# A change to a kernel

A Trainium2 kernel in raw Bass. Each change is traced through the code before it is run; then its result is given, and at the end why.

## The inputs

From the reference program:

~~~python
kernel_name = 'mk_decoder_postln_d1_seqx_r4_51a430'
~~~

The reference program's inputs, by name, type and shape:

~~~text
x: float32 [4, 1024, 256]
ctx_1024: float32 [4, 154, 256]
L0_attn_W_in: float32 [1024, 256]
L0_attn_conv_w: float32 [512, 1, 4]
L0_attn_conv_b: float32 [512]
L0_attn_W_x: float32 [33, 512]
L0_attn_A_log: float32 [512, 16]
L0_attn_D_param: float32 [512]
L0_attn_W_dt: float32 [512, 1]
L0_attn_b_dt: float32 [512]
L0_attn_W_out: float32 [256, 512]
L0_xattn_Wq: float32 [256, 16, 16]
L0_xattn_Wk: float32 [256, 16, 16]
L0_xattn_Wv: float32 [256, 16, 16]
L0_xattn_bq: float32 [16, 16]
L0_xattn_bk: float32 [16, 16]
L0_xattn_bv: float32 [16, 16]
L0_xattn_Wo: float32 [16, 16, 256]
L0_xattn_bo: float32 [256]
L0_ffn_gate_W: float32 [256, 4]
L0_ffn_gate_b: float32 [4]
L0_ffn_W1: float32 [4, 256, 256]
L0_ffn_b1: float32 [4, 256]
L0_ffn_g1: float32 [4, 256]
L0_ffn_be1: float32 [4, 256]
L0_ffn_W2: float32 [4, 256, 256]
L0_ffn_b2: float32 [4, 256]
L0_ffn_g2: float32 [4, 256]
L0_ffn_be2: float32 [4, 256]
~~~

## The kernel

This version passes the check below. Parts that the changes do not touch are left out, as marked.

~~~python
import concourse.bass as bass
from concourse import mybir
from contextlib import ExitStack
import math
import numpy as np
F32 = mybir.dt.float32
BF16 = mybir.dt.bfloat16
ALU = mybir.AluOpType
ACT = mybir.ActivationFunctionType
AX = mybir.AxisListType
P = 128
BATCH, L, DM = 4, 1024, 256
DI, NS, TAPS = 512, 16, 4
CT = DI // P
# ... lines 15 to 17 left out
TC = 256
HALO = TAPS - 1
CPB = L // TC
NCH = BATCH * CPB
CTT = TC // P
PARTS = 3
BC = 2 * NS
PROJ = PARTS * BC + 1
LN_EPS = 1e-5
PAR = {"A_log": (0, NS), "conv_w": (64, TAPS), "conv_b": (80, 1), "D": (84, 1), "W_dt": (88, 1), "b_dt": (92, 1)}
MASKS = 96
PAR_COLS = 98
NL = L // HALF
NH, HD, S = 16, 16, 154
BLK = 32
HG = P // BLK
G = NH // HG
# ... lines 35 to 38 left out
def mamba_block(nc, x, xT, w_in, w_x, w_out, par, ident_sb, ident, sel_bc, sel_p, bc_dram, x1, ahead, s_ahead, ps, early, late, shared,
                w, ctxT):
    with ExitStack() as ctx:
        def sb(name, shape, dt=F32):
            return ctx.enter_context(nc.sbuf_tensor(name, shape, dt))
        def sem(name):
            return ctx.enter_context(nc.semaphore(name))
# ... lines 46 to 51 stand in the diff
        USERS = [(n, h) for n in range(NS) for h in range(2)]
        EMIT = []
        for n in range(NS):
            if n in KEPT:
# ... lines 56 to 58 left out
        w_ssm, diag_w, xi, w_gate, xT_sb, w_x_sb = (early[n] for n in ("w_ssm", "diag_w", "xi", "w_gate", "xT", "w_x"))
        dt_sb, u_sb, c_bc = (early[n] for n in ("dt", "u", "c_bc"))
# ... lines 61 to 63 left out
        ones = sb("ones", [1, P])
# ... lines 65 to 70 left out
        xs = sb("xs", [P, 2, CT, TC])
        gate = sb("gate", [P, 2, CTT, DI])
        relu = sb("relu", [P, CT, TC])
# ... lines 74 to 86 left out
        yg = sb("yg", [P, CTT, DI])
        y_sb = sb("y_sb", [P, CTT, DI])
# ... lines 89 to 92 left out
        squares = relu[:, 0, :]
# ... lines 94 to 99 left out
        b_ps = [ps[:, k, :] for k in range(2)]
        bu_ps = [ps[:, 2 + k, :] for k in range(3)]
        y_ps = ps[:, 5:5 + CTT, :].rearrange("p a n -> p (a n)")
        w_ps = ps[:, 7, :]
        def col(name, j, k=0):
            first, per = PAR[name]
            return par_sb[:, first + j * per + k:first + j * per + k + 1]
        s_in_w = sem("s_in_w")
        s_ident = sem("s_ident")
        s_xi = sem("s_xi")
        s_xic = sem("s_xic")
        s_halo = sem("s_halo")
        s_v = sem("s_v")
# ... lines 113 to 118 stand in the diff
        s_cb = [[sem(f"s_cb{q}{h}") for h in range(2)] for q in range(2)]
        s_x1 = [sem(f"s_x1{q}") for q in range(2)]
        s_cst = sem("s_cst")
        s_par = sem("s_par")
        s_in = sem("s_in")
        s_xc = sem("s_xc")
        s_zc = sem("s_zc")
# ... lines 126 to 132 left out
        s_abs = sem("s_abs")
        s_sp = sem("s_sp")
        s_dt = sem("s_dt")
        s_u = sem("s_u")
# ... lines 137 to 160 left out
        s_ones = sem("s_ones")
# ... lines 162 to 169 left out
        def at(i, per, more=0):
            b, r = i
            return r * per + more if b is None else b * (CPB * per) + (r * per + more)
# ... lines 173 to 178 left out
        def bu_bank(i, n, h):
            return bu_ps[at(i, len(USERS), USERS.index((n, h))) % 3]
# ... lines 181 to 187 left out
        def is_first(i):
            return i[0] is None and i[1] == 0
# ... lines 190 to 200 left out
        def _(sp):
# ... lines 202 to 208 left out
            def load_c(k):
# ... lines 210 to 214 left out
                if not is_first(k):
# ... lines 216 to 223 left out
            def turn(i, prepare, finish, settle):
                k = shift(i, 1)
                if i[0] is not None or i[1] + 2 < NCH:
                    sp.wait_ge(s_in, at(i, 4, 4))
# ... lines 228 to 234 left out
                if i[1] == NCH - 2:
                    sp.wait_ge(s_in, 4 * NCH)
# ... lines 237 to 255 left out
            for dst, src in ahead:
                sp.dma_start(dst, src).then_inc(s_ahead, 16)
# ... lines 258 to 264 left out
        def _(pe):
            def in_proj(k, pair):
                q = k[1] % 2
                if pair == 0:
                    pe.wait_ge(s_xT[q], loads(k))
                    if not is_first(k):
                        pe.wait_ge(s_abs, at(k, 2 * CT, 0))
                        pe.wait_ge(s_r, at(k, CTT, 0))
                else:
                    pe.wait_ge(s_xic, at(k, 2, 1))
# ... lines 275 to 279 left out
                last.then_inc(s_xi, 1)
            def conv(k, pair):
                first = k[1] % CPB == 0
                if pair == 0:
                    pe.wait_ge(s_xic, at(k, 2, 2))
                    if not first:
                        pe.wait_ge(s_halo, k[1] - k[1] // CPB)
                else:
                    pe.wait_ge(s_xc, at(k, CT, 2))
# ... lines 289 to 295 left out
                last.then_inc(s_in, 1)
            def z_tile(k, t):
                if t == 0:
                    pe.wait_ge(s_xc, at(k, CT, CT))
                else:
                    pe.wait_ge(s_zc, at(k, CTT, t))
# ... lines 302 to 304 left out
                last.then_inc(s_in, 1)
            def project(k):
                pe.wait_ge(s_silu, at(k, 1, 1))
                pe.wait_ge(s_zc, at(k, CTT, CTT))
# ... lines 309 to 316 left out
            def y_back(k, t):
                if t == 0:
                    more = k[0] is not None or k[1] + 2 < NCH
                    pe.wait_ge(s_y, at(k, 16, 48))
                    pe.wait_ge(s_abs, at(k, 2 * CT, 6 * CT) if more else 2 * CT * NCH)
# ... lines 322 to 355 left out
            def add_state(i, n):
                if n == 0:
                    pe.wait_ge(s_y, at(i, 16, 32))
                if n == SKIP_AT:
                    for t in range(CTT):
                        for j in range(CT):
                            nc.tensor.matmul(y_ps[:, t * DI + j * P:t * DI + (j + 1) * P],
                                             xs[:, i[1] % 2, j, t * P:(t + 1) * P], diag_D[:, j, :],
                                             start=False, stop=False, skip_group_check=True)
                pe.wait_ge(s_sc, at(i, NS, RING + n + 1))
                for t in range(CTT):
                    for j in range(CT):
                        last = nc.tensor.matmul(y_ps[:, t * DI + j * P:t * DI + (j + 1) * P],
                                                state_c[:, n % RING, j, t * P:(t + 1) * P], ident_sb[:, :],
                                                start=n == 0 and j == 0, stop=n == NS - 1, is_transpose=True,
                                                skip_group_check=True)
                last.then_inc(s_sum, 1)
            def context(u):
# ... lines 374 to 379 left out
                for t in range(TT // 2):
                    last = nc.tensor.matmul(w_ps[:, t * P:(t + 1) * P], stage[:, half * (TT // 2) + t, c * P:(c + 1) * P],
                                            ident_sb[:, :], start=t == 0, stop=True, is_transpose=True, skip_group_check=True)
                last.then_inc(s_xt, 1)
            def keys(h):
                if h == 0:
                    pe.wait_ge(s_ahead, len(ahead) * 16)
                    pe.wait_ge(s_ctx, 16)
                    pe.wait_ge(s_abs, 2 * CT * NCH)
                else:
                    pe.wait_ge(s_r, CTT * NCH)
                for e in range(2):
                    g = 2 * h + e
                    for c in range(KT):
                        last = nc.tensor.matmul(w_ps[:, e * TC:e * TC + S], w["wk"][:, c, g * P:(g + 1) * P], ctx_sb[:, c, :],
# ... lines 395 to 408 left out
            def values(rem):
                if not rem:
                    pe.wait_ge(s_ones, 1)
                    pe.wait_ge(s_xtc, NL * KT)
                    for c in range(KT):
                        nc.tensor.matmul(w_ps[:, :], ctx_sb[:, c, 0:SM], w["wv"][:, c, :], start=c == 0, stop=False)
                    nc.tensor.matmul(w_ps[:, :], ones[0:1, 0:SM], w["bv"][0:1, :], start=False, stop=True).then_inc(s_kv, 1)
                    return
                pe.wait_ge(s_kvc, 2)
                for j in range(HG):
                    dst = w_ps[BLK * j:BLK * j + SR, 0:P].rearrange("p (g c) -> p g c", c=BLK)
# ... lines 420 to 422 left out
                    last = nc.tensor.matmul(dst, ones[0:1, 0:SR], mine(w["bv"][0:1, :]), start=False, stop=True)
                last.then_inc(s_kv, 1)
            def round_max(r):
# ... lines 426 to 428 left out
                elif r < TOP - 1:
                    pe.wait_ge(s_max, r)
                elif r == TOP - 1:
# ... lines 432 to 434 left out
                elif r == TOP + 1:
                    pe.wait_ge(s_max, r)
                elif r == TOP + 2:
# ... lines 438 to 441 left out
                t, pair = r // 2, 2 * (r % 2)
                for m in range(2):
                    for j in range(HG):
                        rows = slice(BLK * j, BLK * (j + 1))
                        last = nc.tensor.matmul(ps[:, base + j, m * S:(m + 1) * S], qT[rows, pair + m, t * P:(t + 1) * P],
                                                kT[rows, pair + m, :], start=True, stop=True)
# ... lines 448 to 454 left out
            def turn(i, prepare, finish, settle):
# ... lines 456 to 472 left out
                for n in range(NS):
                    if n + 2 < NS:
                        b_row(i, n + 2)
                    elif prepare:
# ... lines 477 to 479 left out
                    elif finish:
                        add_state(last, NS + n - LAG)
                    for place, what in work:
                        if place == n:
# ... lines 484 to 489 stand in the diff
                for e in range(2):
                    j = 2 * pair + e
                    for c in range(KT):
# ... lines 493 to 508 stand in the diff
                last = nc.tensor.matmul(w_ps[0:PROJ, 0:TC], w_x_sb[:, j, :], xs[:, 0, j, :], start=j == 0, stop=j == CT - 1)
            last.then_inc(s_proj, 1)
            pe.wait_ge(s_projc, 1)
            nc.tensor.matmul(bu_ps[2][:, 0:TC], sel_p_sb[:, :], proj[:, 0, :], start=True, stop=True)
            nc.tensor.matmul(y_ps[:, 0:TC], sel_p_sb[:, :], proj[:, 0, :], start=True, stop=True).then_inc(s_step, 1)
            pe.wait_ge(s_gate_w, 16)
            pe.wait_ge(s_projc, 2)
            for t, dst in ((0, w_ps[:, :]), (1, y_ps[:, DI:2 * DI])):
                for c in range(KT):
                    last = nc.tensor.matmul(dst, xT_sb[:, 0, c, t * P:(t + 1) * P], w_gate[:, c, :],
                                            start=c == 0, stop=c == KT - 1)
                last.then_inc(s_in, 1)
# ... lines 521 to 526 stand in the diff
            turns(pe, turn)
            last = (None, NCH - 1)
            add_state(last, NS - 3)
            round_max(0)
# ... lines 531 to 549 left out
        def _(act):
            def take_xi(k, pair):
                if pair == 0 and k[1]:
                    act.wait_ge(s_in, at(k, 4, -2))
                    if k[1] % CPB:
                        nc.scalar.activation(xi[:, :, 0:HALO], xi[:, :, TC:TC + HALO], ACT.Copy).then_inc(s_halo, 1)
                        act.wait_ge(s_halo, k[1] - k[1] // CPB)
                act.wait_ge(s_xi, at(k, 2, pair + 1))
                nc.scalar.activation(xi[:, 2 * pair:2 * pair + 2, HALO:HALO + TC],
                                     w_ps[:, :].rearrange("p (j n) -> p j n", j=2), ACT.Copy).then_inc(s_xic, 1)
            def take_conv(k, h):
                act.wait_ge(s_in, at(k, 4, h + 1))
                if h == 0 and (k[0] is not None or k[1] >= 2):
                    act.wait_ge(s_sum, at(k, NS, RING + 2 - 2 * NS))
                for e in range(2):
                    j = 2 * h + e
                    nc.scalar.activation(xs[:, k[1] % 2, j, :], w_ps[:, e * TC:(e + 1) * TC], ACT.Identity,
                                         bias=col("conv_b", j)).then_inc(s_xc, 1)
            def take_z(k):
                act.wait_ge(s_in, at(k, 4, 3))
                nc.scalar.activation(zc[:, :], w_ps[:, :], ACT.Copy).then_inc(s_zc, 1)
            def silus(k):
                q = k[1] % 2
                nc.scalar.preload_act_table_set("silu_and_others")
                act.wait_ge(s_xc, at(k, CT, CT))
                nc.scalar.activation(xs[:, q, :, :], xs[:, q, :, :], ACT.Silu).then_inc(s_silu, 1)
                act.wait_ge(s_in, at(k, 4, 2 + CTT))
                act.wait_ge(s_y, at(k, 16, 16))
                nc.scalar.activation(gate[:, q, 1, :], w_ps[:, :], ACT.Silu).then_inc(s_zc, 1)
                if k[1] == 1:
                    nc.scalar.activation(gate[:, 0, :, :], gate[:, 0, :, :], ACT.Silu).then_inc(s_gate, 1)
                act.wait_ge(s_zc, at(k, CTT, 1))
                nc.scalar.activation(gate[:, q, 0, :], zc[:, :], ACT.Silu).then_inc(s_gate, 1)
                nc.scalar.preload_act_table_set("natural_log_exp_and_others")
            def copies(k):
                act.wait_ge(s_proj, at(k, 1, 1))
                nc.scalar.activation(proj[:, k[1] % 2, :], w_ps[0:PROJ, 0:TC], ACT.Copy).then_inc(s_projc, 1)
                nc.scalar.activation(lead[:, :], w_ps[0:PARTS * BC, 0:TC], ACT.Identity,
                                     scale=par_sb[0:PARTS * BC, MASKS:MASKS + 1]).then_inc(s_projc, 1)
            def first_decay(k):
                act.wait_ge(s_arg, at(k, 1, 1))
                nc.scalar.activation(first_dA[:, k[1] % 2, :, :], first_dA[:, k[1] % 2, :, :], ACT.Exp).then_inc(s_dA, 1)
            def next_lead(k):
                act.wait_ge(s_split, at(k, 2, 1))
                nc.scalar.activation(lead[:, :], rest[:, :], ACT.Identity,
                                     scale=par_sb[0:PARTS * BC, MASKS + 1:MASKS + 2]).then_inc(s_lead, 1)
            def terms(k, j):
                if j == 0:
                    act.wait_ge(s_step, at(k, 1, 1))
                nc.scalar.activation(dt_sb[:, k[1] % 2, j, :], w_ps[:, 0:TC], ACT.Abs,
                                     scale=col("W_dt", j), bias=col("b_dt", j)).then_inc(s_abs, 1)
                nc.scalar.activation(relu[:, j, :], w_ps[:, 0:TC], ACT.Relu,
                                     scale=col("W_dt", j), bias=col("b_dt", j)).then_inc(s_abs, 1)
            def softplus(k):
                d = dt_sb[:, k[1] % 2, :, :]
                act.wait_ge(s_abs, at(k, 2 * CT, 2 * CT))
                nc.scalar.activation(d, d, ACT.Exp, scale=-1.0).then_inc(s_sp, 1)
                act.wait_ge(s_sp, at(k, 2, 1))
                nc.scalar.activation(d, d, ACT.Ln, bias=1.0).then_inc(s_sp, 1)
            def take_y_back(k, t):
                act.wait_ge(s_yb, at(k, CTT, t + 1))
                nc.scalar.activation(y_sb[:, t, :], w_ps[:, :], ACT.Copy).then_inc(s_yc, 1)
            def take_sum(k, t):
                act.wait_ge(s_out, at(k, CTT, t + 1))
                nc.scalar.activation(res[:, k[1] % 2, t, :], w_ps[:, 0:DM], ACT.Copy,
                                     accum_out=total[:, t:t + 1]).then_inc(s_r, 1)
            def spreads(k):
                act.wait_ge(s_mv, at(k, 1, 1))
                for t in range(CTT):
                    if k[1] or t:
                        act.wait_ge(s_st, at(k, CTT, t))
                    nc.scalar.activation(squares, res[:, k[1] % 2, t, :], ACT.Square, bias=mean[:, t:t + 1],
                                         accum_out=spread[:, t:t + 1]).then_inc(s_st, 1)
            def normalise(k):
                act.wait_ge(s_nw, at(k, 6, 6))
                for t in range(CTT):
                    tile = res[:, k[1] % 2, t, :]
                    nc.scalar.activation(tile, tile, ACT.Identity, scale=rstd[:, t:t + 1],
                                         bias=shift_sb[:, t:t + 1]).then_inc(s_norm, 1)
            def guess(k):
                act.wait_ge(s_nw, at(k, 6, 1))
                nc.scalar.activation(lnv[:, :], var[:, :], ACT.Ln).then_inc(s_ln, 1)
                act.wait_ge(s_ln, at(k, 2, 1))
                nc.scalar.activation(rstd[:, :], lnv[:, :], ACT.Exp, scale=-0.5).then_inc(s_ln, 1)
# ... lines 634 to 645 stand in the diff
                    psum_decay(i, n - 1)
            def psum_decay(i, n):
                for h in range(2):
                    act.wait_ge(s_scan, bu_free(i, n, h))
                    bank = bu_bank(i, n, h)[:, :].rearrange("p (j n) -> p j n", j=2)
                    nc.scalar.activation(bank[:, :, 0], zeros[:, :], ACT.Copy)
                    for e in range(2):
                        j = 2 * h + e
                        nc.scalar.activation(bank[:, e, 1:], dt_sb[:, i[1] % 2, j, 1:], ACT.Exp,
                                             scale=negA[:, j * NS + n:j * NS + n + 1]).then_inc(s_decay, 1)
            def take_context(u):
                half, c = u // KT, u % KT
                act.wait_ge(s_xt, u + 1)
                nc.scalar.activation(x1T[:, c, half * HALF:(half + 1) * HALF], w_ps[:, :], ACT.Copy).then_inc(s_xtc, 1)
            def take_keys(h):
# ... lines 661 to 664 left out
                for e in range(2):
                    g = 2 * h + e
                    nc.scalar.activation(kT[:, g, :], w_ps[:, e * TC:e * TC + S], ACT.Identity,
                                         bias=w["bqk"][:, G + g:G + g + 1]).then_inc(s_kp, 1)
            def spare_keys():
                act.wait_ge(s_kp, G)
                act.wait_ge(s_clear, 1)
                for j in range(HG):
                    rows = slice(BLK * j, BLK * (j + 1))
                    nc.scalar.activation(kTr[rows, :, BLK * j:BLK * j + SR], kT[rows, :, SM:S], ACT.Copy).then_inc(s_kvc, 1)
            def take_values(rem):
                act.wait_ge(s_kv, 3 if rem else 2)
                if not rem:
                    nc.scalar.activation(v_sb[:, :, :].rearrange("p h c -> p (h c)"), w_ps[:, :], ACT.Copy).then_inc(s_kvc, 2)
                    return
                act.wait_ge(s_clear, 2)
                for j in range(HG):
                    rows = slice(BLK * j, BLK * j + SR)
                    nc.scalar.activation(v_rem[rows, :, BLK * j:BLK * (j + 1)],
                                         w_ps[rows, 0:P].rearrange("p (g c) -> p g c", c=BLK), ACT.Copy).then_inc(s_kvc, 1)
            def take_query(v):
# ... lines 686 to 690 left out
                nc.scalar.activation(qT[:, g, half * HALF:(half + 1) * HALF], ps[:, 7 if v < G + 3 else 4, :], ACT.Identity,
                                     scale=HD ** -0.5, bias=w["bqk"][:, g:g + 1]).then_inc(s_qc, 1)
            def turn(i, prepare, finish, settle):
# ... lines 694 to 697 left out
                if prepare:
                    work += [(3, lambda: take_xi(k, 0)), (4, lambda: take_xi(k, 1)), (5, lambda: take_conv(k, 0)), (7, lambda: take_conv(k, 1)), (8, lambda: take_z(k)),
                             (10, lambda: silus(k)), (11, lambda: copies(k)),
                             (12, lambda: terms(k, 0)), (12, lambda: terms(k, 1)), (12, lambda: terms(k, 2)),
                             (12, lambda: terms(k, 3)), (12, lambda: softplus(k)),
# ... lines 703 to 712 left out
                if i[1] == NCH - 1:
                    work += [(4, lambda: take_keys(1)), (5, lambda: take_context(0)), (5, lambda: take_context(1)),
                             (6, lambda: take_context(2)), (7, lambda: take_context(3)), (8, lambda: take_values(False)),
                             (9, lambda: take_values(True))]
                    work += [(10 + max(v - 1, 0), lambda v=v: take_query(v)) for v in range(G + 1)]
# ... lines 718 to 726 stand in the diff
            act.wait_ge(s_par_in, 16)
            nc.scalar.activation(negA[:, :], par_sb[:, 0:CT * NS], ACT.Exp).then_inc(s_par, 1)
            first, last = (None, 0), (None, NCH - 1)
            nc.scalar.preload_act_table_set("silu_and_others")
            for pair in range(2):
# ... lines 732 to 753 stand in the diff
            for t in range(CTT):
                take_sum(shift(last, -1), t)
            take_query(G + 1)
# ... lines 757 to 769 left out
        def _(pool):
            def make_dt(k):
                q = k[1] % 2
                pool.wait_ge(s_sp, at(k, 2, 2))
                nc.gpsimd.tensor_tensor(dt_sb[:, q, :, :], dt_sb[:, q, :, :], relu[:, :, :], ALU.add).then_inc(s_dt, 1)
            def make_u(k):
                q = k[1] % 2
                pool.wait_ge(s_dt, at(k, 1, 1))
                nc.gpsimd.tensor_tensor(u_sb[:, q, :, :], dt_sb[:, q, :, :], xs[:, q, :, :], ALU.mult).then_inc(s_u, 1)
            def first_arg(k):
# ... lines 780 to 782 left out
                pool.wait_ge(s_dt, at(k, 1, 1))
                nc.gpsimd.tensor_tensor(first_dA[:, q, :, :], dt_sb[:, q, :, 0].unsqueeze(1).to_broadcast([P, NS, CT]),
                                        negA[:, :].rearrange("p (j n) -> p n j", n=NS), ALU.mult).then_inc(s_arg, 1)
            def injections(k, first, last):
                if k[1] % CPB == 0:
                    pool.sem_inc(s_inj, 1)
                    return
                if first == 0:
                    pool.wait_ge(s_dA, at(k, 1, 1))
                pool.wait_ge(s_carry, at(k, NS, last - NS))
                nc.gpsimd.tensor_tensor(inject[:, first:last, :], first_dA[:, k[1] % 2, first:last, :],
                                        carry[:, first:last, :], ALU.mult).then_inc(s_inj, 1)
# ... lines 795 to 803 left out
            def variance(k):
                pool.wait_ge(s_norm, at(k, CTT, CTT))
                pool.wait_ge(s_st, at(k, CTT, CTT))
                nc.gpsimd.tensor_scalar(var[:, :], spread[:, :], 1.0 / DM, LN_EPS, ALU.mult, ALU.add).then_inc(s_nw, 1)
# ... lines 808 to 811 left out
            def newton(k):
# ... lines 813 to 817 left out
                nc.gpsimd.tensor_scalar(newt[:, :], newt[:, :], -0.5, 1.5, ALU.mult, ALU.add).then_inc(s_nw, 1)
# ... lines 819 to 822 left out
            def product_b(i, n):
                c, later = OFF.index(n), i[1] % CPB
                if c == 0:
                    pool.wait_ge(s_u, at(i, 1, 1))
# ... lines 827 to 829 left out
                elif not is_first(i):
                    pool.wait_ge(s_scan, scanned(shift(i, -1), OFF[c - 2], 1))
                tile = ub_tile(i, n)
                nc.gpsimd.tensor_tensor(tile, u_sb[:, i[1] % 2, :, :], b_bc[:, c, :].unsqueeze(1).to_broadcast([P, CT, TC]),
                                        ALU.mult).then_inc(s_ub, 1 if later else 2)
                if later:
# ... lines 836 to 838 left out
                    nc.gpsimd.tensor_tensor(tile[:, :, 0], tile[:, :, 0], inject[:, n, :], ALU.add).then_inc(s_ub, 1)
            def clear(tile):
                nc.gpsimd.memset(tile[:, :, :], 0.0).then_inc(s_clear, 1)
            def turn(i, prepare, finish, settle):
# ... lines 843 to 856 left out
                for n in range(NS):
# ... lines 858 to 860 left out
                    pool.wait_ge(s_sum, at(i, NS, n + 1))
                    nc.gpsimd.tensor_tensor(state_c[:, n % RING, :, :], state[:, n % RING, :, :],
                                            c_bc[:, q, n, :].unsqueeze(1).to_broadcast([P, CT, TC]),
                                            ALU.mult).then_inc(s_sc, 1)
# ... lines 865 to 875 stand in the diff
            product_b(first, OFF[0])
            turns(pool, turn)
            clear(neg[1])
            for k in (shift(last, -1), last):
# ... lines 880 to 883 left out
        def _(dve):
            def take_y(k):
# ... lines 886 to 888 left out
                if not is_first(k):
                    dve.wait_ge(s_yb, at(k, CTT, 0))
                nc.vector.tensor_tensor(yg[:, :, :], y_ps[:, :].rearrange("p (t n) -> p t n", t=CTT), gate[:, q, :, :],
                                        ALU.mult).then_inc(s_y, 16)
            def make_bu(i, n, h):
# ... lines 894 to 900 stand in the diff
                dve.wait_ge(s_scan, bu_free(i, n, h))
                nc.vector.tensor_tensor(bu_bank(i, n, h)[:, :].rearrange("p (j n) -> p j n", j=2),
                                        u_sb[:, i[1] % 2, 2 * h:2 * h + 2, :],
                                        b_ps[n % 2][:, 0:TC].unsqueeze(1).to_broadcast([P, 2, TC]),
                                        ALU.mult).then_inc(s_bu, 1 if i[1] % CPB else 2)
            def add_carry(i, n, h):
# ... lines 907 to 911 left out
                elif m == 2 * (NS - RING):
# ... lines 913 to 915 left out
                nc.vector.tensor_tensor(begin, begin, inject[:, n, 2 * h:2 * h + 2], ALU.add).then_inc(s_bu, 1)
            def scans(i, n, h):
                if h == 0:
                    dve.wait_ge(s_sc, at(i, NS, n + 1))
                pair = slice(2 * h, 2 * h + 2)
                flat = lambda tile: tile[:, pair, :].rearrange("p j n -> p (j n)")
# ... lines 922 to 929 left out
                nc.vector.tensor_tensor_scan(state[:, n % RING, pair, :].rearrange("p j n -> p (j n)"), a, b,
                                             0.0, ALU.mult, ALU.add).then_inc(s_scan, 1)
            def step(i, n, prepare, between):
                make_bu(i, n, 1)
# ... lines 934 to 937 left out
                if n + 1 < NS:
                    make_bu(i, n + 1, 0)
                elif prepare:
                    make_bu(shift(i, 1), 0, 0)
# ... lines 942 to 945 left out
                elif prepare:
# ... lines 947 to 971 left out
            dve.sem_inc(s_bu, 8)
            dve.sem_inc(s_sc, RING)
            dve.wait_ge(s_par_in, 16)
            dve.wait_ge(s_ident, 16)
            for j in range(CT):
                for tap in range(TAPS - 1, -1, -1):
                    nc.vector.tensor_scalar(diag_w[:, tap, j, :], ident_sb[:, :], col("conv_w", j, tap), None,
                                            ALU.mult).then_inc(s_wc, 1)
            dve.wait_ge(s_par, 1)
            nc.vector.tensor_scalar(negA[:, :], negA[:, :], -1.0, None, ALU.mult).then_inc(s_par, 1)
# ... lines 982 to 987 stand in the diff
            nc.vector.tensor_scalar(lead[:, :], rest[:, :], par_sb[0:PARTS * BC, MASKS + 1:MASKS + 2], None,
                                    ALU.mult).then_inc(s_lead, 1)
            dve.wait_ge(s_step, 1)
            for j in range(CT):
                nc.vector.tensor_scalar(relu[:, j, :], y_ps[:, 0:TC], col("W_dt", j), col("b_dt", j),
# ... lines 993 to 1006 stand in the diff
            take_y(last)
            for r in range(2, TOP + 1):
                round_max(r)
# ... lines 1010 to 1013 left out
def attn_ffn_block(nc, x1, ctxT, ident_sb, w, w1, w2, ps, late, shared, bo, g2, be2, bias_rows, before, out):
    U = G * NL
    NT = TT // TG
    with ExitStack() as ctx:
        def sb(name, shape, dt=F32):
            return ctx.enter_context(nc.sbuf_tensor(name, shape, dt))
        def sem(name):
            return ctx.enter_context(nc.semaphore(name))
# ... lines 1022 to 1139 left out
        def _(sp):
# ... lines 1141 to 1175 left out
        def _(pe):
            def transposes(src, bank, done):
                for u in range(NL * KT):
# ... lines 1179 to 1183 left out
                    last.then_inc(done, 1)
# ... lines 1185 to 1217 left out
            def round_max(b, r, base, free):
# ... lines 1219 to 1224 left out
                t, pair = r // 2, 2 * (r % 2)
                if r % HB < 2:
                    pe.wait_ge(s_qc, b * U + (r // HB) * G + pair + 2)
# ... lines 1228 to 1245 left out
            def turn(b, more, tail):
                def scores(u):
                    g, half = u // NL, u % NL
                    tokens = slice(half * HALF, (half + 1) * HALF)
                    def pair(i):
# ... lines 1251 to 1256 left out
                    if u == 0:
# ... lines 1258 to 1260 left out
                        pair(0).then_inc(s_s2, 1)
# ... lines 1262 to 1264 left out
                        pair(1).then_inc(s_s2, 2)
                    else:
                        pe.wait_ge(s_exp, b * 3 * U + 3 * (u - 1) + 2)
                        pair(0)
                        pair(1).then_inc(s_s2, 2)
                        rest().then_inc(s_s2, 1)
                def values(u):
# ... lines 1272 to 1277 left out
                    for j in range(HG):
                        last = nc.tensor.matmul(ps[BLK * j:BLK * (j + 1), 5 + u % 2, :], v_sb[:, HG * g + j, :],
                                                pT[:, HG * (u % 2) + j, :], start=False, stop=True,
                                                skip_group_check=True)
# ... lines 1282 to 1314 left out
                def gate():
# ... lines 1316 to 1344 left out
                for n in range(NT):
# ... lines 1346 to 1358 left out
                    for i in range(TG):
                        t = n * TG + i
                        pe.wait_ge(s_pre, b * 2 * TT + (TT + t + 1))
                        for e in range(E):
# ... lines 1363 to 1365 left out
                            for k in range(KT):
                                last = nc.tensor.matmul(dst, hT[:, e * KT + k, i * P:(i + 1) * P],
                                                        w2_sb[:, e * KT + k, :], start=False, stop=k == KT - 1,
                                                        skip_group_check=True)
# ... lines 1370 to 1389 left out
        def _(act):
            def copy_transposed(b, dst, bank, ready, done):
                for u in range(NL * KT):
                    half, k = u // KT, u % KT
                    act.wait_ge(ready, b * TRB + u + 1)
                    nc.scalar.activation(dst[:, k, half * HALF:(half + 1) * HALF], ps[:, bank + u, :],
                                         ACT.Copy).then_inc(done, 1)
            def query(b, u):
                half, g = u // G, u % G
                act.wait_ge(s_q, b * U + u + 1)
                nc.scalar.activation(qT[:, g, half * HALF:(half + 1) * HALF], ps[:, 4 + g, :], ACT.Identity,
                                     scale=HD ** -0.5, bias=bqk_sb[:, g:g + 1]).then_inc(s_qc, 1)
            def final_guess(b):
                act.wait_ge(s_fnw, 5 * b + 1)
                nc.scalar.activation(flnv[:, :], fvar[:, :], ACT.Ln).then_inc(s_fln, 1)
                act.wait_ge(s_fln, 2 * b + 1)
                nc.scalar.activation(frstd[:, :], flnv[:, :], ACT.Exp, scale=-0.5).then_inc(s_fln, 1)
            def guess(b, n):
                cols = STB if n else TT
                act.wait_ge(s_nw, b * NWB + (5 * n + 1))
                nc.scalar.activation(lnv[:, 0:cols], var[:, 0:cols], ACT.Ln).then_inc(s_ln, 1)
                act.wait_ge(s_ln, b * LNB + (2 * n + 1))
                nc.scalar.activation(rstd[:, 0:cols], lnv[:, 0:cols], ACT.Exp, scale=-0.5).then_inc(s_ln, 1)
            def gate_exp(b):
                act.wait_ge(s_gd, b * GDB + 5)
                nc.scalar.activation(wgt[:, :, :], wgt[:, :, :], ACT.Exp).then_inc(s_ge, 1)
            def weigh_tile(b, n, i, pairs):
                if i == 0 and 0 in pairs:
                    act.wait_ge(s_shift, b * NT + (n + 1))
                for e in pairs:
                    c = i * E + e
                    tile = big[:, n, i, e * DM:(e + 1) * DM]
                    last = nc.scalar.activation(tile, tile, ACT.Identity, scale=scale2[:, n, c:c + 1],
                                                 bias=shift2[:, n, c:c + 1])
                if E - 1 in pairs:
                    last.then_inc(s_n2, 1)
            def turn(b, more, tail):
                def exps(u):
                    if u >= 2:
                        act.wait_ge(s_pv, b * U + u - 1)
                    for i in range(2):
                        act.wait_ge(s_s2, b * 3 * U + 3 * u + i + 1)
                        nc.scalar.activation(pT[:, HG * (u % 2) + 2 * i:HG * (u % 2) + 2 * i + 2, :],
                                             ps[:, 2 * i:2 * i + 2, :], ACT.Exp).then_inc(s_exp, 1)
                    act.wait_ge(s_s2, b * 3 * U + 3 * u + 3)
                    nc.scalar.activation(pT_rem[:, u % 2, :], ps[:, 4 + 3 * (u % 2), :], ACT.Exp).then_inc(s_exp, 1)
                def preset(t):
# ... lines 1437 to 1442 left out
                    nc.scalar.activation(ps[:, 2 * (t % 2):2 * (t % 2) + 2, :],
                                         biases[:, t // TT, :].rearrange("p (a n) -> p a n", a=2),
                                         ACT.Copy).then_inc(s_pre, 1)
# ... lines 1446 to 1468 left out
                for t in range(TT):
                    act.wait_ge(s_l1, b * TT + t + 1)
                    nc.scalar.activation(big[:, t // TG, t % TG, :].rearrange("p (a n) -> p a n", a=2),
                                         ps[:, 2 * (t % 2):2 * (t % 2) + 2, :], ACT.Copy).then_inc(s_l1c, 1)
# ... lines 1473 to 1477 left out
                def evict(t):
                    act.wait_ge(s_l2, b * TT + t + 1)
                    nc.scalar.activation(big[:, t // TG, t % TG, :].rearrange("p (a n) -> p a n", a=2),
                                         ps[:, 2 * (t % 2):2 * (t % 2) + 2, :], ACT.Copy).then_inc(s_l2c, 1)
                for n in range(NT):
                    for c in range(E * KT):
# ... lines 1484 to 1487 left out
                        nc.scalar.activation(hT[:, c, :], ps[:, 4 + m % 3, :], ACT.Relu, scale=lnp_sb[:, c:c + 1],
                                             bias=lnp_sb[:, E * KT + c:E * KT + c + 1]).then_inc(s_hc, 1)
# ... lines 1490 to 1512 left out
                if not more:
# ... lines 1514 to 1519 left out
                    for t in range(TG):
                        nc.scalar.activation(acc[:, t, :], sum_bank(t), ACT.Identity, scale=frstd[:, t:t + 1],
                                             bias=fshift[:, t:t + 1]).then_inc(s_fact, 1)
# ... lines 1523 to 1525 left out
        def _(pool):
            def residual(b):
                pool.wait_ge(s_x, b * 16 + 16)
                nc.gpsimd.tensor_tensor(xa[:, :, :], xa[:, :, :], bo_sb[:, :].unsqueeze(1).to_broadcast([P, TT, DM]),
                                        ALU.add).then_inc(s_xb, 1)
# ... lines 1531 to 1553 left out
        def _(dve):
# ... lines 1555 to 1712 left out
            def turn(b, more, tail):
# ... lines 1714 to 1718 left out
                def bias(count):
# ... lines 1720 to 1860 left out
def decoder_block(nc, x, xT, w_in, w_x, w_out, par, ident, sel_bc, sel_p, ctxT, wq, wk, wv, wo, bo, bqk, bv,
# ... lines 1862 to 1865 left out
    with ExitStack() as ctx:
# ... lines 1867 to 1870 left out
        ps = ctx.enter_context(nc.psum_tensor("ps", [P, 8, HALF], F32))
        def area(name, size):
            return ctx.enter_context(nc.sbuf_tensor(name, [P, size], F32))
        def views(whole, *shapes):
            made, first = [], 0
# ... lines 1876 to 1917 left out
    before = np.tri(E, k=-1, dtype=np.float32).reshape(E * E)
# ... lines 1919 to 1967 left out
~~~

## The check

Each version is built for the chip and then run in the instruction-level simulator with its race detector on. The run must end, and the outputs must be finite and agree with the reference within bounds. A version can fail by a data race, a semaphore race, a deadlock, NaN or inf, wrong values, a read of memory that it has not written, or a refusal by the build. The simulator fills memory that was never written with NaN and refuses most reads of bytes that still belong to an earlier tile.

## Change 1, to the kernel above

~~~diff
--- before.py
+++ after.py
@@ -46,6 +46,7 @@
         RING = 4
         LAG = 3
         SKIP_AT = 4
+        WARM = 10
         OFF, APART = (2, 5, 8), 3
         KEPT = [n for n in range(NS) if n not in OFF]
         NO, NK = len(OFF), len(KEPT)
@@ -113,6 +114,10 @@
         s_gate_w = sem("s_gate_w")
         s_par_in = sem("s_par_in")
         s_wc = sem("s_wc")
+        s_cv = sem("s_cv")
+        s_sph = sem("s_sph")
+        s_dth = sem("s_dth")
+        s_uh = sem("s_uh")
         s_const = sem("s_const")
         s_xT = [sem(f"s_xT{q}") for q in range(2)]
         s_res = [sem(f"s_res{q}") for q in range(2)]
@@ -484,6 +489,9 @@
                             what()
             pe.sem_inc(s_r, 2 * CTT)
             first = (None, 0)
+            pe.wait_ge(s_ones, 1)
+            for _ in range(WARM):
+                nc.tensor.matmul(w_ps[:, 0:P], ones[0:1, :], ones[0:1, :], start=True, stop=True)
             pe.wait_ge(s_in_w, 16)
             pe.wait_ge(s_xT[0], 16)
             for pair in range(2):
@@ -493,16 +501,14 @@
                         last = nc.tensor.matmul(bu_ps[pair][:, e * TC:(e + 1) * TC], w_ssm[:, c, j * P:(j + 1) * P],
                                                 xT_sb[:, 0, c, :], start=c == 0, stop=c == KT - 1)
                 last.then_inc(s_xi, 1)
-            pe.wait_ge(s_wc, TAPS * CT)
-            for pair in range(2):
-                pe.wait_ge(s_xic, pair + 1)
-                for e in range(2):
-                    j = 2 * pair + e
-                    for back in range(TAPS):
-                        last = nc.tensor.matmul(b_ps[pair][:, e * TC + back:(e + 1) * TC], diag_w[:, TAPS - 1 - back, j, :],
-                                                xi[:, j, HALO:HALO + TC - back], start=back == 0, stop=back == TAPS - 1,
-                                                skip_group_check=True)
-                last.then_inc(s_in, 1)
+            pe.wait_ge(s_wc, TAPS * 2)
+            pe.wait_ge(s_xic, 1)
+            for j in range(2):
+                for back in range(TAPS):
+                    last = nc.tensor.matmul(b_ps[0][:, j * TC + back:(j + 1) * TC], diag_w[:, TAPS - 1 - back, j, :],
+                                            xi[:, j, HALO:HALO + TC - back], start=back == 0, stop=back == TAPS - 1,
+                                            skip_group_check=True)
+            last.then_inc(s_in, 2)
             pe.wait_ge(s_const, 4 * 16)
             for j in range(CT):
                 pe.wait_ge(s_xc, j + 1)
@@ -521,6 +527,7 @@
                 if t == 0:
                     b_row(first, 0)
                     b_row(first, 1)
+            pe.wait_ge(s_wc, TAPS * CT)
             pe.wait_ge(s_par, 2 + CT)
             pe.wait_ge(s_v, CT)
             pe.wait_ge(s_zc, CTT)
@@ -634,12 +641,17 @@
             def step(i, n):
                 act.wait_ge(s_scan, at(i, 2 * NS, 2 * n + 2))
                 if n == 0:
-                    act.wait_ge(s_dt, at(i, 1, 1))
+                    if is_first(i):
+                        act.wait_ge(s_dth, 1)
+                    else:
+                        act.wait_ge(s_dt, at(i, 1, 1))
                 if n >= RING or not is_first(i):
                     nc.scalar.activation(carry[:, (n - RING) % NS, :], state[:, n % RING, :, TC - 1],
                                          ACT.Copy).then_inc(s_carry, 1)
                 if n in KEPT:
                     for j in range(CT):
+                        if is_first(i) and n == 0 and j == 2:
+                            act.wait_ge(s_dt, 1)
                         nc.scalar.activation(decay_tile(i, n)[:, j, 1:], dt_sb[:, i[1] % 2, j, 1:], ACT.Exp,
                                              scale=negA[:, j * NS + n:j * NS + n + 1]).then_inc(s_decay, 1)
                 if n - 1 in OFF:
@@ -718,9 +730,15 @@
                     work += [(15, lambda: spare_keys())]
                 for n in range(NS):
                     step(i, n)
+                    if n == 0 and is_first(i):
+                        first_gate()
                     for place, what in work:
                         if place == n:
                             what()
+            def first_gate():
+                for t, src in ((0, w_ps[:, :]), (1, y_ps[:, DI:2 * DI])):
+                    act.wait_ge(s_in, CTT + t + 1)
+                    nc.scalar.activation(gate[:, 0, t, :], src, ACT.Copy).then_inc(s_zc, 1)
             act.sem_inc(s_scan, RING * 2)
             act.wait_ge(s_zero, 1)
             act.sem_inc(s_y, 32)
@@ -732,22 +750,28 @@
                 act.wait_ge(s_xi, pair + 1)
                 nc.scalar.activation(xi[:, 2 * pair:2 * pair + 2, HALO:HALO + TC],
                                      bu_ps[pair][:, :].rearrange("p (j n) -> p j n", j=2), ACT.Copy).then_inc(s_xic, 1)
-            for j in range(CT):
-                act.wait_ge(s_in, j // 2 + 1)
-                nc.scalar.activation(xs[:, 0, j, :], b_ps[j // 2][:, (j % 2) * TC:(j % 2 + 1) * TC], ACT.Silu,
+            act.wait_ge(s_in, 2)
+            for j in range(2):
+                nc.scalar.activation(xs[:, 0, j, :], b_ps[0][:, j * TC:(j + 1) * TC], ACT.Silu,
                                      bias=col("conv_b", j)).then_inc(s_xc, 1)
+            for j in range(2, CT):
+                act.wait_ge(s_cv, TAPS * (j - 1))
+                nc.scalar.activation(xs[:, 0, j, :], xs[:, 0, j, :], ACT.Silu).then_inc(s_xc, 1)
             act.sem_inc(s_silu, 1)
             nc.scalar.preload_act_table_set("natural_log_exp_and_others")
             copies(first)
             act.wait_ge(s_step, 1)
-            for j in range(CT):
-                nc.scalar.activation(dt_sb[:, 0, j, :], bu_ps[2][:, 0:TC], ACT.Abs,
-                                     scale=col("W_dt", j), bias=col("b_dt", j)).then_inc(s_abs, 1)
+            for h in range(2):
+                for j in (2 * h, 2 * h + 1):
+                    nc.scalar.activation(dt_sb[:, 0, j, :], bu_ps[2][:, 0:TC], ACT.Abs,
+                                         scale=col("W_dt", j), bias=col("b_dt", j)).then_inc(s_abs, 1)
+                d = dt_sb[:, 0, 2 * h:2 * h + 2, :]
+                act.wait_ge(s_abs, 2 * h + 2)
+                nc.scalar.activation(d, d, ACT.Exp, scale=-1.0).then_inc(s_sph, 1)
+                act.wait_ge(s_sph, 2 * h + 1)
+                nc.scalar.activation(d, d, ACT.Ln, bias=1.0).then_inc(s_sph, 1)
             act.sem_inc(s_abs, CT)
-            softplus(first)
-            for t, src in ((0, w_ps[:, :]), (1, y_ps[:, DI:2 * DI])):
-                act.wait_ge(s_in, CTT + t + 1)
-                nc.scalar.activation(gate[:, 0, t, :], src, ACT.Copy).then_inc(s_zc, 1)
+            act.sem_inc(s_sp, 2)
             act.sem_inc(s_dA, 1)
             act.wait_ge(s_par, 2)
             turns(act, turn)
@@ -865,11 +889,11 @@
                     for place, what in work:
                         if place == n:
                             what()
+            nc.gpsimd.memset(ones[:, :], 1.0).then_inc(s_ones, 1)
             nc.gpsimd.memset(zeros[:, :], 0.0)
             nc.gpsimd.memset(decay[:, :, :, 0], 0.0).then_inc(s_zero, 1)
             pool.sem_inc(s_sum, RING)
             pool.sem_inc(s_norm, CTT)
-            nc.gpsimd.memset(ones[:, :], 1.0).then_inc(s_ones, 1)
             first, last = (None, 0), (None, NCH - 1)
             pool.sem_inc(s_arg, 1)
             injections(first, 0, NS - RING)
@@ -894,7 +918,9 @@
                 if n in OFF:
                     return
                 m = 2 * n + h
-                if m == 0:
+                if is_first(i) and m == 0:
+                    dve.wait_ge(s_uh, 1)
+                elif m == 0 or is_first(i) and m == 1:
                     dve.wait_ge(s_u, at(i, 1, 1))
                 if h == 0:
                     dve.wait_ge(s_b, at(i, NK, rank(n) + 1))
@@ -982,6 +1008,16 @@
             for j in range(CT):
                 nc.vector.tensor_scalar(diag_D[:, j, :], ident_sb[:, :], col("D", j), None, ALU.mult).then_inc(s_par, 1)
             first, last = (None, 0), (None, NCH - 1)
+            dve.wait_ge(s_xic, 2)
+            for j in range(2, CT):
+                src, done = xi[:, j, HALO:HALO + TC], TAPS * (j - 2)
+                nc.vector.tensor_scalar(xs[:, 0, j, :], src, col("conv_w", j, TAPS - 1), col("conv_b", j),
+                                        ALU.mult, ALU.add).then_inc(s_cv, 1)
+                for back in range(1, TAPS):
+                    dve.wait_ge(s_cv, done + back)
+                    nc.vector.scalar_tensor_tensor(out=xs[:, 0, j, back:], in0=src[:, 0:TC - back],
+                                                   scalar=col("conv_w", j, TAPS - 1 - back), in1=xs[:, 0, j, back:],
+                                                   op0=ALU.mult, op1=ALU.add).then_inc(s_cv, 1)
             dve.wait_ge(s_projc, 2)
             nc.vector.tensor_tensor(rest[:, :], proj[0:PARTS * BC, 0, :], lead[:, :], ALU.subtract).then_inc(s_split, 1)
             dve.wait_ge(s_split, 1)
@@ -993,14 +1029,17 @@
                                         ALU.mult, ALU.add).then_inc(s_v, 1)
             dve.wait_ge(s_lead, 1)
             nc.vector.tensor_tensor(parts[:, 0, :], rest[:, :], lead[:, :], ALU.subtract).then_inc(s_split, 1)
-            dve.wait_ge(s_v, CT)
-            dve.wait_ge(s_sp, 2)
-            d = dt_sb[:, 0, :, :]
-            nc.vector.scalar_tensor_tensor(out=d, in0=relu[:, :, :], scalar=0.0, in1=d, op0=ALU.max,
-                                           op1=ALU.add).then_inc(s_dt, 1)
-            dve.wait_ge(s_dt, 1)
-            nc.vector.tensor_tensor(u_sb[:, 0, :, :], d, xs[:, 0, :, :], ALU.mult).then_inc(s_u, 1)
-            make_bu(first, 0, 0)
+            for h, dt_done, u_done in ((0, s_dth, s_uh), (1, s_dt, s_u)):
+                pair = slice(2 * h, 2 * h + 2)
+                d = dt_sb[:, 0, pair, :]
+                dve.wait_ge(s_v, 2 * h + 2)
+                dve.wait_ge(s_sph, 2 * h + 2)
+                nc.vector.scalar_tensor_tensor(out=d, in0=relu[:, pair, :], scalar=0.0, in1=d, op0=ALU.max,
+                                               op1=ALU.add).then_inc(dt_done, 1)
+                dve.wait_ge(dt_done, 1)
+                nc.vector.tensor_tensor(u_sb[:, 0, pair, :], d, xs[:, 0, pair, :], ALU.mult).then_inc(u_done, 1)
+                if h == 0:
+                    make_bu(first, 0, 0)
             turns(dve, turn)
             round_max(0)
             round_max(1)
~~~

### Trace

1. The hunks in order.
- `WARM = 10`; new semaphores `s_cv`, `s_sph`, `s_dth`, `s_uh`.
- PE: after `s_ones >= 1`, ten matmuls of `ones` into `w_ps[:, 0:P]` (bank 7).
- PE: the first convolution keeps only j = 0, 1 in `b_ps[0]` (bank 0), waits `s_wc >= 8`, `s_xic >= 1`, adds 2 to `s_in`.
- PE: `s_wc >= 16` moves to just before the turns.
- ACT `step`: first chunk waits `s_dth`, then `s_dt` at j = 2.
- ACT: the two gate copies (banks 7 and 6, `s_zc`) move behind `step(first, 0)` as `first_gate`.
- ACT: Silu split into j = 0, 1 from bank 0 and j = 2, 3 in place on `xs` after `s_cv`; softplus in halves on `s_sph`; `s_sp` raised by `sem_inc`.
- Pool: the `ones` memset moves first.
- DVE `make_bu`: `s_uh` for m = 0, `s_u` for m = 1 in the first chunk.
- DVE: convolution of j = 2, 3 into `xs[:, 0, j, :]`, counted on `s_cv`.
- DVE: dt and u in halves on `s_dth`/`s_uh` and `s_dt`/`s_u`.

2. Warm-up operands. `ones[0:1, :]` is [1, 128] fp32 on both sides, so K = 1, M = 128, N = 128, and the output is 128 partitions × 128 fp32 = 512 bytes, inside one bank. The memset precedes the read through `pe.wait_ge(s_ones, 1)`. Could the ten writes collide with the later projection into `w_ps[0:PROJ, 0:TC]`? All are matmuls starting at row 0. The Trainium skill, "PSUM — Partial Sum Buffer", states that matmuls start and complete in program order. The projection's `start=j == 0` clears bank 7's bits and overwrites, so no 1.0 survives in the partitions and columns that `copies` reads. The first reader of bank 7 waits `s_proj >= 1`, which comes after all of these matmuls.

3. PE convolution. DVE builds `diag_w` with j outer and 4 taps inner, so `s_wc = 8` means j = 0, 1 are done. `s_xic >= 1` covers `xi[:, 0:2]`. In bank 0, j = 0 back 0 starts columns 0:256 and backs 1 to 3 add onto 1:256, 2:256 and 3:256. The j = 1 start clears bits only after group 0 has ended. `s_in` jumps from 0 to 2. ACT now waits for 2, and the gate matmuls bring 3 and 4, matching `CTT + t + 1`. No printed wait asks for 1 any more: `take_conv` runs with k ≥ 1, giving 5. In-turn `conv` needs j = 2, 3 of `diag_w`, and the moved `s_wc >= 16` supplies that.

4. DVE convolution. `s_xic >= 2` covers `xi[:, 2:4]`, and `par_sb` was awaited through `s_par_in`. For j = 2, done = 0: the `tensor_scalar` gives `s_cv` 1, then waits 1, 2, 3 give 2, 3, 4. For j = 3, done = 4: the counts are 5, then waits 5, 6, 7 give 8. ACT waits `TAPS * (j - 1)` = 4 and 8, which match. Output column t receives `src[t - back]` times tap `3 - back`, the same as on PE, with the bias added once. The ACT Silu for j = 2, 3 carries no bias. Both tensor inputs and the scalar are fp32 SBUF operands starting at partition 0, and `out` equals `in1` exactly. Only `HALO:` columns are read.

5. Does ACT overwrite `xi` before DVE has read it? `take_xi(1, 0)` copies the halo and rewrites `xi` after `s_in >= at(1, 4, -2) = 2`, which now covers only PE's reads. However, ACT has already executed `act.wait_ge(s_cv, 8)` in its prologue, and that value comes from completion of the last DVE read. This closes it.

6. `s_xc` still counts 1 to 4 in j order on ACT, and the projection waits j + 1. A cycle check follows. From ACT the DVE convolution needs only `s_par >= 1` and `s_xic = 2`, both of which ACT gives before waiting on `s_cv`. DVE's `s_projc >= 2` comes after the convolution, so there is no loop.

7. Softplus halves. For h = 0: Abs gives `s_abs` 1, 2; wait 2; Exp gives `s_sph` 1; wait 1; Ln gives 2. For h = 1: `s_abs` 3, 4; wait 4; Exp 3; wait 3; Ln 4. Then `sem_inc(s_abs, 4)` gives 8 = 2·CT. It now follows the wait for 4, so the two kinds of increment are ordered. `s_sp` gets 2 by `sem_inc`, before any engine increment of chunk 1. Pool's `make_dt(1)` waits 4, which needs both real increments, and `softplus(1)` waits 3. DVE waits `s_v` 2 and 4 and `s_sph` 2 and 4 before reading `relu` and `d`.

8. Readers of dt and u. `s_dt = 1` and `s_u = 1` now come from half 1. Do they imply that half 0 completed? DVE waits `s_dth >= 1` before u half 0, and waits `s_uh >= 1` inside `make_bu(first, 0, 0)` (m = 0; n = 0 is not in `OFF`). Both waits precede half 1. So Pool's `product_b` wait `s_u >= 1` covers all four j. ACT's decay reads j = 0, 1 after `s_dth` and j = 2, 3 after `s_dt`. `make_bu(first, 0, 1)` reads u j = 2, 3 after `s_u >= 1`. The u product reads `xs` written by the Silus, ordered through `s_xc`, `s_proj`, `s_projc >= 2`.

9. Bank 2 written earlier: `make_bu(first, 0, 0)` uses `bu_ps[0]`, which ACT read for `xi` pair 0. That read completed before `s_xic = 2`, which DVE awaited. The ACT Abs of half 1 may still be reading `bu_ps[2]`, which is bank 4, a different bank. User index 2 takes bank 4 only after `s_u`, which follows `s_sph = 4` and so `s_abs = 4`. `b_ps[0]` is read after `s_b >= 1`, and `b_row(first, 0)` is issued after the t = 0 gate matmul, which needs only `s_projc = 2`. Its body is left out.

10. Moved gate copies. The removed block carried waits `s_in` 3 and 4, and `first_gate` keeps both. Bank 6 (`y_ps[:, DI:]`) and bank 7 must not be rewritten before the copies. `pe.wait_ge(s_zc, CTT)` stands before `turns(pe, turn)`. DVE reads bank 5 for `relu`, not bank 6 or 7.

11. Deadlock from that move? PE blocks on `s_zc = 2` until ACT passes `step(first, 0)`. That step needs `s_scan >= 2`, already 8 from `sem_inc`, then `s_dth`, then `s_dt`. `s_dt` lies behind `make_bu(first, 0, 0)`, which needs `s_b >= 1`, issued before PE's block. It also needs `bu_free`, whose body is left out; the call already stood before any scan. `s_par >= 2` comes from DVE's early `negA`. No printed wait needs a PE turn. Copy appears in every table set. The gate Silu in `silus(1)` is at place 10 and follows waits that depend on PE having passed `s_zc = 2`.

12. Forecast. Counts per chunk on `s_in`, `s_xc`, `s_abs`, `s_sp`, `s_dt`, `s_u` and `s_zc` are unchanged, and no printed access is left unordered. The riskiest new access is DVE's read of `xi[:, 2:4]` against ACT's rewrite in `take_xi(1, ·)`, closed by `act.wait_ge(s_cv, TAPS * (j - 1))` at value 8. The next is the late read of banks 6 and 7, closed by `pe.wait_ge(s_zc, CTT)`. The version should pass.

Verdict before the run: it passes the check (chance of passing: 80 in 100).

### Result

The version passed the check.

## Why change 1 passed

A near version failed with a data race:

~~~text
PsumBankConflict: PSUM bank conflict (core 0): Activation READ(ps) and the earlier DVE READ(ps) both use PSUM bank 3, partitions 0-31, and nothing orders them: the earlier instruction is DVE instruction #22 and engine Activation is only synchronized with DVE instructions through #0.
[cut]
~~~

From that version to this one:

~~~diff
--- before.py
+++ after.py
@@ -1009,7 +1009,7 @@
                 nc.vector.tensor_scalar(diag_D[:, j, :], ident_sb[:, :], col("D", j), None, ALU.mult).then_inc(s_par, 1)
             first, last = (None, 0), (None, NCH - 1)
-            dve.wait_ge(s_xi, 2)
+            dve.wait_ge(s_xic, 2)
             for j in range(2, CT):
-                src, done = bu_ps[1][:, (j - 2) * TC:(j - 1) * TC], TAPS * (j - 2)
+                src, done = xi[:, j, HALO:HALO + TC], TAPS * (j - 2)
                 nc.vector.tensor_scalar(xs[:, 0, j, :], src, col("conv_w", j, TAPS - 1), col("conv_b", j),
                                         ALU.mult, ALU.add).then_inc(s_cv, 1)
~~~

The most fragile new access is the DVE convolution of j = 2, 3, which needs data that PE leaves in `bu_ps[1]`, that is `ps[:, 3, :]`, bank 3. ACT copies that bank into `xi[:, 2:4]` once `s_xi` reaches 2. The near version waited `dve.wait_ge(s_xi, 2)` and read `bu_ps[1]` directly, so ACT and DVE were released by the same PE increment and both read bank 3 with nothing between them. The message names an Activation READ and DVE READ #22 on bank 3. Likely these are that copy and the first `tensor_scalar` of the convolution: 16 `diag_w`, 1 `negA` and 4 `diag_D` instructions precede it.

The rule comes from the Trainium skill, "PSUM — Partial Sum Buffer": two engines on one bank and quadrant at once collide, reads against reads included, and the readers can get wrong data. The message agrees.

The passing version reads `xi[:, j, HALO:HALO + TC]` in SBUF behind `dve.wait_ge(s_xic, 2)`, which is the completion of ACT's copy, so only ACT reads bank 3 there. The later rewrite of `xi` is held by `act.wait_ge(s_cv, TAPS * (j - 1))` at 8; a version without it was not run. The pass speaks for the simulator only.

On a chip. No chip run of this version is shown, and a pass in the simulator leaves that open.

The trace in hindsight. Step 4 decided it: "`s_xic >= 2` covers `xi[:, 2:4]`" is the wait that the near version lacked, though the trace never noted that the SBUF source keeps DVE off bank 3. Step 5 closed the rewrite of `xi`. One clause of step 9 is false: the t = 0 gate matmul does not need only `s_projc = 2`, since `pe.wait_ge(s_gate_w, 16)` stands just before that wait; the conclusion of the step does not change. Steps 9 and 11 rested on the left-out bodies of `b_row` and `bu_free`, and step 9 on the order of `USERS`, which `bu_bank` counts. The pass settles, for the simulator, that moving `first_gate` behind `step(first, 0)` brings no deadlock and that the bare `sem_inc` on `s_abs` and `s_sp` raises no semaphore race.

To carry over. When work moves from PE to DVE and its input sits in a PSUM bank that ACT also evacuates, check that the new reader is ordered with ACT's copy, for instance by waiting on its completion, and not only by the PE increment that releases both; two engines reading one bank and quadrant with nothing to order them collide.
